# A change to a kernel

A Trainium2 kernel in raw Bass. Each change is traced through the code before it is run; then its result is given, and at the end why.

## The inputs

From the reference program:

~~~python
kernel_name = 'mk_flamingo_gated_d1_seqx_r8_8587a5'
~~~

The reference program's inputs, by name, type and shape:

~~~text
x: float32 [16, 256, 128]
ctx_1024: float32 [16, 1601, 128]
g_xattn: float32 [1]
g_ffn: float32 [1]
L0_xattn_Wk: float32 [128, 128]
L0_xattn_Wv: float32 [128, 128]
L0_xattn_bv: float32 [128]
L0_xattn_Wq: float32 [128, 128]
L0_xattn_bq: float32 [128]
L0_xattn_Wo: float32 [128, 128]
L0_xattn_bo: float32 [128]
L0_ffn_router_w: float32 [8, 128]
L0_ffn_expert_gate: float32 [8, 128, 256]
L0_ffn_expert_up: float32 [8, 128, 256]
L0_ffn_expert_down: float32 [8, 256, 128]
L0_ffn_shared_gate: float32 [128, 256]
L0_ffn_shared_up: float32 [128, 256]
L0_ffn_shared_down: float32 [256, 128]
~~~

## The kernel

This version passes the check below. Parts that the changes do not touch are left out, as marked.

~~~python
import concourse.bass as bass
from concourse import mybir
from contextlib import ExitStack
F32 = mybir.dt.float32
F32R = mybir.dt.float32r
I32 = mybir.dt.int32
U32 = mybir.dt.uint32
ALU = mybir.AluOpType
ACT = mybir.ActivationFunctionType
AX = mybir.AxisListType
def flamingo_layer(nc, x, ctx_t, ctx_n, ctx_tail, weights, bias_row, expert_gu, expert_down, shared_gu, shared_down, out):
    B, D, NK = ctx_t.shape
    T = x.shape[1] // 128
    NT = B * T
    E = expert_down.shape[0]
    FF = expert_down.shape[1]
    FC = FF // 128
    BANK = 512
    KC = -(-NK // 128)
    KF = NK // 128
    KR = NK - KF * 128
    SB = -(-NK // BANK)
    NKP = NK + NK % 2
    HALF = 2 * BANK
    SCALE = float(D) ** -0.5
    EPS = 1e-5
    REGION = NT + 1
    NJ = NT + E - 1
    SPARE = NJ - NT
    EMPTY = E + SPARE
    ROWS = (E * REGION + SPARE) * 128
    SLOTS = -(-NJ // 4) * 4
    EARLY = 16
    RETURN = 8
    ADDED = B // 2 - 1
    WARM = 8
    DEPTH = 4
    assert D == 128 and T == 2 and SB == 4 and KC - KF == 1 and B % 2 == 0 and B >= E + 6 and E % 2 == 0 and FC == 2 and EARLY % 2 == 0
    sorted_x = nc.dram_tensor("sorted_x", (ROWS, D + 1), F32).ap()
    token_y = nc.dram_tensor("token_y", ((NT + EMPTY) * 128, D), F32).ap()
    ctx = ExitStack()
    with ctx:
        def sb(name, shape, dt=F32):
            return ctx.enter_context(nc.sbuf_tensor(name, shape, dt))
        def pb(name, shape, dt=F32):
            return ctx.enter_context(nc.psum_tensor(name, shape, dt))
        X = sb("X", [128, B, T, D])
        ctx_raw = [sb(f"ctx_raw{i}", [128, NKP]) for i in range(2)]
        ctx_hi = [sb(f"ctx_hi{i}", [128, NKP], F32R) for i in range(2)]
        ctx_lo = [sb(f"ctx_lo{i}", [128, NKP], F32R) for i in range(2)]
        ctx_rows = [sb(f"ctx_rows{i}", [128, KC, D]) for i in range(2)]
        probs = [sb(f"probs{i}", [128, NK]) for i in range(T)]
        probs_t_all = sb("probs_t_all", [128, 2 * KC * T * 128])
        probs_t = [probs_t_all[:, i * KC * T * 128:(i + 1) * KC * T * 128].rearrange("p (c t q) -> p c t q", t=T, q=128)
                   for i in range(2)]
        y_token = probs_t_all[:, 0:NT * D].rearrange("p (n d) -> p n d", d=D)
        q_hi = [sb(f"q_hi{i}", [128, T * 128], F32R) for i in range(2)]
        q_lo = [sb(f"q_lo{i}", [128, T * 128], F32R) for i in range(2)]
        xn = sb("xn", [128, T, D])
        xn_t = sb("xn_t", [128, T * 128])
        o_t = sb("o_t", [128, T * 128])
        w_in = sb("w_in", [128, 4 * D + E + 2])
        w_q, w_k, w_v, w_o = (w_in[:, n * D:(n + 1) * D] for n in range(4))
        w_router = w_in[:, 4 * D:4 * D + E]
        b_q, b_v = (w_in[:, 4 * D + E + n:4 * D + E + n + 1] for n in range(2))
        row_in = sb("row_in", [128, D + 2])
        m_qk = sb("m_qk", [128, D])
        c_qk = sb("c_qk", [128, 1])
        w_vo = sb("w_vo", [128, D])
        b_vo = sb("b_vo", [128, D])
        b_v_cols = sb("b_v_cols", [128, 128])
        g_tanh = sb("g_tanh", [128, 2])
        ident = sb("ident", [128, 128])
        ones = sb("ones", [128, 128])
        empty = sb("empty", [128, EMPTY, D + 1])
        before = sb("before", [128, 128])
        powers = sb("powers", [128, 2, T])
        stats = sb("stats", [128, T, 6])
        mv = sb("mv", [128, 2, T, 2])
        rstd = sb("rstd", [128, 2, T])
        stats2 = sb("stats2", [128, T, 6])
        mv2 = sb("mv2", [128, 2, T, 2])
        rstd2 = sb("rstd2", [128, 2, T])
        mx = sb("mx", [128, 2, 2])
        neg_max = sb("neg_max", [128, 2])
        den = sb("den", [128, 2, T, 2])
        den_sum = sb("den_sum", [128, T])
        den_inv = sb("den_inv", [128, T])
        xn2 = [sb(f"xn2_{i}", [128, T, D]) for i in range(2)]
        xn2_new = sb("xn2_new", [128, T * 128])
        xn2_t = sb("xn2_t", [128, NT, 128])
        rank_i = sb("rank_i", [128, T, E], I32)
        rank_f = sb("rank_f", [128, T, E])
        region_i = sb("region_i", [128, T, E], I32)
        region_f = sb("region_f", [128, T, E])
        top = sb("top", [128, 2, T])
        tie = sb("tie", [128, T, E])
        first = sb("first", [128, T])
        onehot = sb("onehot", [128, 2, T, E])
        seen = sb("seen", [128, T, E])
        place = sb("place", [128, T, E])
        row_f = sb("row_f", [128, T])
        row_new = [sb(f"row_new{i}", [128, T], U32) for i in range(2)]
        e_top = sb("e_top", [128, 2, T])
        score = sb("score", [128, T])
        xs = [sb(f"xs{i}", [128, T, D + 1]) for i in range(2)]
        number_i = sb("number_i", [128, 2 * T], I32)
        empty_i = sb("empty_i", [128, EMPTY], I32)
        count_f = sb("count_f", [128, E])
        count_i = sb("count_i", [128, E], I32)
        tiles = sb("tiles", [128, E])
        tiles_end = sb("tiles_end", [128, E])
        up_to = sb("up_to", [128, E, E])
        up_to_tiles = sb("up_to_tiles", [128, E, E])
        slot_i = sb("slot_i", [128, SLOTS, 1], I32)
        slot_f = sb("slot_f", [128, SLOTS, 1])
        past = sb("past", [128, SLOTS, E])
        slot_expert = sb("slot_expert", [128, SLOTS])
        slot_base = sb("slot_base", [128, SLOTS])
        slot_tile = sb("slot_tile", [128, SLOTS])
        slot_tile_i = sb("slot_tile_i", [128, SLOTS], I32)
        slot_weight_i = sb("slot_weight_i", [128, SLOTS], I32)
        w_gu_hi = sb("w_gu_hi", [128, 2 * FF * (E + 1)], F32R)
        w_gu_lo = sb("w_gu_lo", [128, 2 * FF * (E + 1)], F32R)
        w_raw = [sb(f"w_raw{i}", [128, 2 * FF]) for i in range(2)]
        w_down = sb("w_down", [128, (E + 1) * FC * D])
        x_sorted = [sb(f"x_sorted{i}", [128, D + 1]) for i in range(DEPTH)]
        y_sorted = [probs[0][:, i * D:(i + 1) * D] for i in range(DEPTH)]
        numbers = sb("numbers", [128, SLOTS], U32)
        number_out = [sb(f"number_out{i}", [128, 1], U32) for i in range(DEPTH)]
        x_hi = [sb(f"x_hi{i}", [128, 128], F32R) for i in range(2)]
        x_lo = [sb(f"x_lo{i}", [128, 128], F32R) for i in range(2)]
        silu = [ctx_raw[0][:, i * FF:(i + 1) * FF] for i in range(2)]
        hid = [ctx_raw[0][:, (2 + i) * FF:(3 + i) * FF] for i in range(2)]
        hid_t = [ctx_raw[1][:, i * FF:(i + 1) * FF].rearrange("p (c q) -> p c q", c=FC) for i in range(2)]
        ps_s = pb("ps_s", [128, SB * BANK])
        ps_t = [pb(f"ps_t{i}", [128, BANK]) for i in range(2)]
        ps_o = pb("ps_o", [128, BANK])
        ps_q = pb("ps_q", [128, BANK])
        ps_place = ps_q[:, 256:256 + T * E].rearrange("p (t e) -> p t e", e=E)
        ps_logit = ps_q[:, 256 + T * E:256 + 2 * T * E].rearrange("p (t e) -> p t e", e=E)
        ps_count = ps_q[:, 256 + 2 * T * E:256 + 2 * T * E + E]
        ps_gu = [ps_s[:, 0:BANK], ps_s[:, BANK:2 * BANK]]
        ps_ht = [ps_s[:, 2 * BANK:3 * BANK], ps_s[:, 3 * BANK:4 * BANK]]
        ps_y = ps_t
        ps_x = [ps_q, ps_o]
        names = ("ld_x ld_x_rest ld_w ld_ffn pads_stored more_pads_stored zeros_stored "
                 "settled const_ready matrix_ready pad_ready gates_ready bias_cols fold_done fold_ready "
                 "scores_done max_part neg_max_ready exp_done turned_done pt_act pt_dve "
                 "stats_part stats_ready veps_ready rstd_ready xn_ready xt_done xt_ready "
                 "query_done q_hi_ready q_lo_ready ctx_hi_ready ctx_lo_ready pv_done o_ready proj_done "
                 "den_part den_ready x_bias_ready x2_ready stats2_part stats2_ready "
                 "veps2_ready rstd2_ready xn2_ready xn2_turned xn2_new_ready xn2_t_ready logits_done "
                 "rank_ready top_ready route_step onehot_ready seen_step seen_ready places_done place_step row_ready numbered numbers_kept number_ready returned "
                 "e_top_ready score_part score_ready xs_ready counted table_step table_ready "
                 "w_gu_in w_hi_ready w_lo_ready x_hi_ready x_lo_ready xs_turned gu_done silu_ready hid_ready hid_turned hid_t_ready down_done y_kept out_ready stored").split()
        S = {n: ctx.enter_context(nc.semaphore(n)) for n in names}
        def ring(name, n):
            return [ctx.enter_context(nc.semaphore(f"{name}{i}")) for i in range(n)]
        ctx_t_in = ring("ctx_t_in", 2)
        ctx_n_in = ring("ctx_n_in", 2)
        scattered = ring("scattered", 2)
        x_sorted_in = ring("x_sorted_in", DEPTH)
        y_out = ring("y_out", DEPTH)
        block = ctx.enter_context(nc.Block())
        def wait(eng, name, count):
            if type(count) is int and count <= 0:
                return
            eng.wait_ge(S[name] if type(name) is str else name, count)
        def settle(eng):
            eng.sem_inc(S["settled"], 1)
        def over_batches(eng, step, behind):
            def alone(b):
                step(b, b // 2, b % 2, lambda k: 0 <= b + k < B)
            for b in range(5):
                alone(b)
            with eng.Fori(2, 2 + E // 2) as i:
                step(2 * i + 1, i, 1, lambda k: True)
                step(2 * i + 2, i + 1, 0, lambda k: True)
            for b in range(5 + E, B + behind):
                alone(b)
        SEGMENTS = [(0, EARLY, 0, False), (EARLY, NJ, 0, True), (EARLY + NJ, NT - EARLY, EARLY, False)]
        def starting(b):
            return type(b) is int and b == 0
        def splits(b):
            return type(b) is not int or b == 4
        def over_items(eng, base, count, step):
            def alone(m):
                step(m, m // DEPTH, m % DEPTH, lambda k: 0 <= m + k < count)
            looped = (count - 1) // DEPTH - 2 if base else 0
            for m in range(2 * DEPTH):
                alone(m)
            if looped:
                with eng.Fori(2, 2 + looped) as i:
                    for k in range(DEPTH):
                        step(DEPTH * i + k, i, k, lambda n: True)
            for m in range(DEPTH * (2 + looped), count + 2):
                alone(m)
        def close_region(eng, e, done):
            n = eng.value_load(count_i[0:1, e:e + 1], min_val=0, max_val=NT * 128)
            eng.dma_start(sorted_x[bass.ds(n + e * REGION * 128, 128), :], empty[:, e, :]).then_inc(S[done], 16)
        @block.sync
        def _(sp):
# ... lines 204 to 207 left out
            def load_rows(b, par):
                sp.dma_start(ctx_rows[par][:, 0:KF, :], ctx_n[b]).then_inc(ctx_n_in[par], 16)
                sp.dma_start(ctx_rows[par][0:KR, KF, :], ctx_tail[b]).then_inc(ctx_n_in[par], 16)
# ... lines 211 to 217 left out
            def load_context(b, par):
                wait(sp, "ctx_lo_ready", b - 1)
                settle(sp)
                sp.dma_start(ctx_raw[par][:, 0:NK], ctx_t[b]).then_inc(ctx_t_in[par], 16)
                wait(sp, "pv_done", b - 1)
                settle(sp)
                load_rows(b, par)
# ... lines 225 to 227 left out
            sp.dma_start(w_raw[0][:, :], shared_gu).then_inc(S["w_gu_in"], 16)
            sp.dma_start(w_down[:, E * FC * D:].rearrange("f (c d) -> f c d", c=FC),
                         shared_down.rearrange("(c f) d -> f c d", c=FC)).then_inc(S["ld_ffn"], 16)
            with sp.Fori(0, E // 2) as i:
                for k in range(2):
# ... lines 233 to 238 left out
                    sp.dma_start(w_raw[1 - k][:, :], expert_gu[:, e, :]).then_inc(S["w_gu_in"], 16)
                    sp.dma_start(w_down[:, bass.ds(e * FC * D, FC * D)].rearrange("f (c d) -> f c d", c=FC),
                                 expert_down[e].rearrange("(c f) d -> f c d", c=FC)).then_inc(S["ld_ffn"], 16)
            for b in range(5 + E, B):
                load_context(b, b % 2)
# ... lines 244 to 252 left out
            def load_sorted(j, k):
                row = sp.value_load(slot_tile_i[0:1, bass.ds(j, 1)], min_val=0, max_val=ROWS // 128 - 1)
                sp.dma_start(x_sorted[k][:, :], sorted_x[bass.ds(row * 128, 128), :]).then_inc(x_sorted_in[k], 16)
            for j in range(DEPTH):
                load_sorted(j, j)
            def load_next(j, k):
                wait(sp, "numbers_kept", j + 1)
                settle(sp)
                load_sorted(j + DEPTH, k)
# ... lines 262 to 276 left out
        def _(pool):
            pool.memset(ident[:, :], 0.0).then_inc(S["const_ready"], 1)
            pool.memset(ones[:, :], 1.0).then_inc(S["const_ready"], 1)
            pool.memset(before[:, :], 1.0).then_inc(S["const_ready"], 1)
# ... lines 281 to 287 left out
            pool.wait_ge(S["const_ready"], 9)
            pool.affine_select(out=ident[:, :], in_=ident[:, :], compare_op=ALU.not_equal, fill=1.0, base=0,
                               pattern=[[-1, 128]], channel_multiplier=1).then_inc(S["matrix_ready"], 1)
            pool.affine_select(out=before[:, :], in_=before[:, :], compare_op=ALU.is_gt, fill=0.0, base=0,
                               pattern=[[1, 128]], channel_multiplier=-1).then_inc(S["matrix_ready"], 1)
            pool.sem_inc(S["w_lo_ready"], 1)
            def number_rows():
                pool.memset(empty[:, :, 0:D], 0.0).then_inc(S["numbered"], 1)
                for i in range(2):
                    pool.tensor_copy(xs[i][:, :, D:D + 1].rearrange("p t o -> p (t o)"),
                                     number_i[:, i * T:(i + 1) * T]).then_inc(S["numbered"], 1)
                pool.tensor_copy(empty[:, :, D:D + 1].rearrange("p n o -> p (n o)"), empty_i[:, :]).then_inc(S["numbered"], 1)
            def reciprocal_std(b, par):
                wait(pool, "stats_ready", b + 1)
                settle(pool)
                pool.tensor_scalar(mv[:, par, :, 1], mv[:, par, :, 1], EPS, None, ALU.add).then_inc(S["veps_ready"], 1)
                wait(pool, "veps_ready", b + 1)
                pool.tensor_tensor(rstd[:, par, :], mv[:, par, :, 1], powers[:, 0, :], ALU.pow).then_inc(S["rstd_ready"], 1)
            def reciprocal_std2(b, par):
                wait(pool, "stats2_ready", b + 1)
                settle(pool)
                pool.tensor_scalar(mv2[:, par, :, 1], mv2[:, par, :, 1], EPS, None, ALU.add).then_inc(S["veps2_ready"], 1)
                wait(pool, "veps2_ready", b + 1)
                pool.tensor_tensor(rstd2[:, par, :], mv2[:, par, :, 1], powers[:, 0, :], ALU.pow).then_inc(S["rstd2_ready"], 1)
            def low_part(b, par):
                wait(pool, "ctx_hi_ready", b + 1)
                pool.tensor_tensor(ctx_lo[par][:, 0:NK], ctx_raw[par][:, 0:NK], ctx_hi[par][:, 0:NK].bitcast(F32),
                                   ALU.subtract).then_inc(S["ctx_lo_ready"], 1)
            def split_low(n, par, e):
                cols = bass.ds(e * 2 * FF, 2 * FF)
                wait(pool, "w_hi_ready", n + 1)
                settle(pool)
                pool.tensor_tensor(w_gu_lo[:, cols], w_raw[par][:, :], w_gu_hi[:, cols].bitcast(F32),
                                   ALU.subtract).then_inc(S["w_lo_ready"], 1)
            def add_bias(b):
                wait(pool, "xn_ready", b + 1)
                settle(pool)
                pool.tensor_tensor(X[:, b, :, :], X[:, b, :, :],
                                   b_vo[:, :].rearrange("p (o d) -> p o d", o=1).to_broadcast([128, T, D]),
                                   ALU.add).then_inc(S["x_bias_ready"], 1)
# ... lines 328 to 350 left out
            def step(b, half, par, has):
                if has(-2):
                    reciprocal_std2(b - 2, par)
                if has(1) and not starting(b):
                    reciprocal_std(b + 1, 1 - par)
                    low_part(b + 1, 1 - par)
                    add_bias(b + 1)
                if has(-3):
                    scatter(b - 3, half + (par - 3) // 2, 1 - par)
                if splits(b):
                    split_low(b - 4, par, b - 5 if type(b) is not int else E)
# ... lines 362 to 372 left out
            def scatter_result(j, group, k):
                wait(pool, y_out[k], 16 * group)
                wait(pool, "numbers_kept", j + 1)
                settle(pool)
                pool.tensor_copy(number_out[k][:, :], numbers[:, bass.ds(j, 1)]).then_inc(S["number_ready"], 1)
                wait(pool, "number_ready", j + 1)
                wait(pool, "y_kept", EARLY + j + 1)
                settle(pool)
                pool.indirect_dma_start(token_y[:, :], bass.IndirectOffsetOnAxis(number_out[k][:, 0:1], 0),
                                        y_sorted[k][:, :], None).then_inc(y_out[k], 16)
# ... lines 383 to 390 left out
        def _(act):
            def high_part(b, half, par):
                wait(act, ctx_t_in[par], 16 * half + 16)
                wait(act, "scores_done", 2 * SB * (b - 1))
                act.activation(ctx_hi[par][:, 0:NK], ctx_raw[par][:, 0:NK], ACT.Copy).then_inc(S["ctx_hi_ready"], 1)
            def keep_xn_t(b):
                wait(act, "xt_done", b + 1)
                wait(act, "query_done", b)
                act.activation(xn_t[:, :], ps_q[:, 0:T * 128], ACT.Copy).then_inc(S["xt_ready"], 1)
            def query_high(b, par):
                wait(act, "query_done", b + 1)
                wait(act, "scores_done", 2 * SB * (b - 1))
                act.activation(q_hi[par][:, :], ps_q[:, T * 128:], ACT.Identity, bias=c_qk[:, 0:1]).then_inc(S["q_hi_ready"], 1)
            def exponentials(b, par, t, parts):
                tile = T * b + t
                if 0 in parts:
                    wait(act, "neg_max_ready", tile + 1)
                    wait(act, "turned_done", 4 * (tile - 1))
                for k in parts:
                    lo, hi = ((0, HALF), (HALF, NK))[k]
                    act.activation(probs[t][:, lo:hi], ps_s[:, lo:hi], ACT.Exp, bias=neg_max[:, t:t + 1],
                                   accum_out=den[:, par, t, k:k + 1]).then_inc(S["exp_done"], 1)
            def keep_turned(b, par, t, g):
                if t == 0:
                    wait(act, "pv_done", b - 1)
                wait(act, "turned_done", 4 * (T * b + t) + g + 1)
                act.activation(probs_t[par][:, 4 * g:4 * g + 4, t, :],
                               ps_t[0][:, :].rearrange("p (c q) -> p c q", c=4), ACT.Copy).then_inc(S["pt_act"], 1)
            def keep_o(b):
                wait(act, "pv_done", b + 1)
                wait(act, "proj_done", b)
                act.activation(o_t[:, :], ps_o[:, 0:T * 128], ACT.Copy).then_inc(S["o_ready"], 1)
            def keep_xn2_t(b):
                wait(act, "xn2_turned", b + 1)
                wait(act, "logits_done", b)
                act.activation(xn2_new[:, :], ps_q[:, 0:T * 128], ACT.Copy).then_inc(S["xn2_new_ready"], 1)
                act.activation(xn2_t[:, bass.ds(T * b, T), :], ps_q[:, 0:T * 128].rearrange("p (t q) -> p t q", t=T),
                               ACT.Copy).then_inc(S["xn2_t_ready"], 1)
            def exp_top(b, par):
                wait(act, "top_ready", b + 1)
                wait(act, "score_ready", b - 1)
                act.activation(e_top[:, par, :], top[:, par, :], ACT.Exp, scale=-1.0).then_inc(S["e_top_ready"], 1)
            def split_high(n, par, e):
                cols = bass.ds(e * 2 * FF, 2 * FF)
                wait(act, "w_gu_in", 16 * n + 16)
                settle(act)
                act.activation(w_gu_hi[:, cols], w_raw[par][:, :], ACT.Copy).then_inc(S["w_hi_ready"], 1)
# ... lines 438 to 479 left out
            def finish(m):
                if m == 5:
                    keep_xn2_t(B - 1)
                elif m == 8:
                    exp_top(B - 1, 1)
            for base, count, tile0, experts in SEGMENTS:
                def stage_high(m, j):
                    if type(m) is not int or m > 1:
                        wait(act, "gu_done", base + m - 1)
                    else:
                        wait(act, "gu_done", base)
                    if experts:
                        wait(act, "xs_turned", m + 1)
                        source = ps_x[j][:, 0:128]
                    else:
                        source = xn2_t[:, tile0 + m, :]
                    settle(act)
                    act.activation(x_hi[j][:, :], source, ACT.Copy).then_inc(S["x_hi_ready"], 1)
                for m in range(2):
                    stage_high(m, m)
                def item(m, group, k, has):
# ... lines 501 to 504 left out
                    if has(-1):
                        wait(act, "hid_turned", base + m)
                        act.activation(hid_t[1 - j][:, :, :], ps_ht[1 - j][:, 0:FF].rearrange("p (c q) -> p c q", c=FC),
                                       ACT.Copy).then_inc(S["hid_t_ready"], 1)
                    if has(2):
# ... lines 510 to 514 left out
        def _(dve):
# ... lines 516 to 519 left out
            def statistics(b, par):
                wait(dve, "stats_ready", b)
                settle(dve)
                for t in range(T):
                    last = dve.bn_stats(stats[:, t, :], X[:, b, t, :])
                last.then_inc(S["stats_part"], 1)
                wait(dve, "stats_part", b + 1)
                wait(dve, "xn_ready", b - 1)
                settle(dve)
                for t in range(T):
                    last = dve.bn_aggr(mv[:, par, t, :], stats[:, t, :])
                last.then_inc(S["stats_ready"], 1)
            def normalize(b, par):
                wait(dve, "rstd_ready", b + 1)
                wait(dve, "xt_done", b)
                for t in range(T):
                    last = dve.tensor_scalar(xn[:, t, :], X[:, b, t, :], mv[:, par, t, 0:1], rstd[:, par, t:t + 1],
                                             ALU.subtract, ALU.mult)
                last.then_inc(S["xn_ready"], 1)
            def part_max(b, t, k):
                tile = T * b + t
                lo, hi = ((0, HALF), (HALF, NK))[k]
                wait(dve, "scores_done", SB * tile + 2 * k + 2)
                dve.tensor_reduce(mx[:, t, k:k + 1], ps_s[:, lo:hi], AX.X, ALU.max, negate=True).then_inc(S["max_part"], 1)
                if k == 1:
                    wait(dve, "max_part", 2 * tile + 2)
                    dve.tensor_tensor(neg_max[:, t:t + 1], mx[:, t, 0:1], mx[:, t, 1:2], ALU.min).then_inc(S["neg_max_ready"], 1)
            def keep_turned(b, par, t, g):
                if t == 0:
                    wait(dve, "pv_done", b - 1)
                wait(dve, "turned_done", 4 * (T * b + t) + g + 1)
                if g == 1:
                    dve.tensor_copy(probs_t[par][:, 4:8, t, :], ps_t[1][:, :].rearrange("p (c q) -> p c q", c=4)).then_inc(S["pt_dve"], 1)
                else:
                    dve.tensor_copy(probs_t[par][0:KR, KF, t, :], ps_t[1][0:KR, 0:128]).then_inc(S["pt_dve"], 1)
            def query_low(b, par):
                wait(dve, "q_hi_ready", b + 1)
                dve.scalar_tensor_tensor(out=q_lo[par][:, :], in0=ps_q[:, T * 128:], scalar=c_qk[:, 0:1],
                                         in1=q_hi[par][:, :].bitcast(F32), op0=ALU.add, op1=ALU.subtract).then_inc(S["q_lo_ready"], 1)
            def result(b, par):
# ... lines 560 to 567 left out
                for t in range(T):
                    last = dve.scalar_tensor_tensor(out=X[:, b, t, :], in0=ps_o[:, (T + t) * 128:(T + t + 1) * 128],
                                                    scalar=den_inv[:, t:t + 1], in1=X[:, b, t, :], op0=ALU.mult, op1=ALU.add)
                last.then_inc(S["x2_ready"], 1)
            def statistics2(b, par):
                wait(dve, "x2_ready", b + 1)
                wait(dve, "stats2_ready", b)
                settle(dve)
                for t in range(T):
                    last = dve.bn_stats(stats2[:, t, :], X[:, b, t, :])
                last.then_inc(S["stats2_part"], 1)
                wait(dve, "stats2_part", b + 1)
                wait(dve, "xn2_ready", b - 1)
                settle(dve)
                for t in range(T):
                    last = dve.bn_aggr(mv2[:, par, t, :], stats2[:, t, :])
                last.then_inc(S["stats2_ready"], 1)
            def normalize2(b, par):
                wait(dve, "rstd2_ready", b + 1)
                wait(dve, "xn2_turned", b - 1)
                wait(dve, "xs_ready", b - 1)
                for t in range(T):
                    last = dve.tensor_scalar(xn2[par][:, t, :], X[:, b, t, :], mv2[:, par, t, 0:1], rstd2[:, par, t:t + 1],
                                             ALU.subtract, ALU.mult)
                last.then_inc(S["xn2_ready"], 1)
            def bcast(v):
                return v.rearrange("p (t o) -> p t o", o=1).to_broadcast([128, T, E])
            def find_top(b, par):
                wait(dve, "logits_done", b + 1)
                wait(dve, "e_top_ready", b - 1)
                dve.tensor_reduce(top[:, par, :], ps_logit, AX.X, ALU.max).then_inc(S["top_ready"], 1)
                wait(dve, "top_ready", b + 1)
                wait(dve, "route_step", 3 * b)
                dve.tensor_tensor(tie[:, :, :], ps_logit, bcast(top[:, par, :]), ALU.is_equal).then_inc(S["route_step"], 1)
            def choose(b, par):
                wait(dve, "route_step", 3 * b + 1)
                dve.tensor_tensor(tie[:, :, :], tie[:, :, :], rank_f[:, :, :], ALU.mult).then_inc(S["route_step"], 1)
                wait(dve, "route_step", 3 * b + 2)
                dve.tensor_reduce(first[:, :], tie[:, :, :], AX.X, ALU.max).then_inc(S["route_step"], 1)
                wait(dve, "route_step", 3 * b + 3)
                dve.tensor_tensor(onehot[:, par, :, :], tie[:, :, :], bcast(first[:, :]), ALU.is_equal).then_inc(S["onehot_ready"], 1)
                wait(dve, "onehot_ready", b + 1)
                wait(dve, "seen_step", b)
                dve.tensor_tensor(seen[:, 1, :], seen[:, 0, :], onehot[:, par, 0, :], ALU.add).then_inc(S["seen_ready"], 1)
            def add_region(b):
                wait(dve, "places_done", b + 1)
                wait(dve, "xn2_t_ready", b + 2 if type(b) is not int or b < B - 2 else b + 1)
                dve.tensor_tensor(place[:, :, :], ps_place, region_f[:, :, :], ALU.add).then_inc(S["place_step"], 1)
            def find_place(b, half, par):
                wait(dve, "place_step", 3 * b + 1)
                dve.tensor_tensor(place[:, :, :], place[:, :, :], onehot[:, par, :, :], ALU.mult).then_inc(S["place_step"], 1)
                wait(dve, "place_step", 3 * b + 2)
                dve.tensor_reduce(row_f[:, :], place[:, :, :], AX.X, ALU.add).then_inc(S["place_step"], 1)
                wait(dve, "place_step", 3 * b + 3)
                wait(dve, scattered[par], 16 * T * half)
                dve.tensor_copy(row_new[par][:, :], row_f[:, :]).then_inc(S["row_ready"], 1)
                dve.tensor_tensor(seen[:, 0, :], seen[:, 1, :], onehot[:, par, 1, :], ALU.add).then_inc(S["seen_step"], 1)
                wait(dve, "row_ready", b + 1)
                settle(dve)
            def step(b, half, par, has):
                if has(-2):
                    result(b - 2, par)
                    statistics2(b - 2, par)
                if has(0):
                    part_max(b, 0, 0)
                if has(-1):
                    keep_turned(b - 1, 1 - par, 1, 1)
                if has(0):
                    part_max(b, 0, 1)
                if has(-2):
                    normalize2(b - 2, par)
                if type(b) is int and b == 1:
                    dve.wait_ge(S["ld_x_rest"], 16)
                if starting(b):
                    query_low(1, 1)
                elif has(1):
                    statistics(b + 1, 1 - par)
                if has(-1):
                    keep_turned(b - 1, 1 - par, 1, 3)
                if has(1) and not starting(b):
                    normalize(b + 1, 1 - par)
                if has(-3):
                    add_region(b - 3)
                if has(0):
                    part_max(b, 1, 0)
                    keep_turned(b, par, 0, 1)
                if has(-2):
                    find_top(b - 2, par)
                if has(0):
                    part_max(b, 1, 1)
                    keep_turned(b, par, 0, 3)
                if has(-3):
                    find_place(b - 3, half + (par - 3) // 2, 1 - par)
                if has(-2):
                    choose(b - 2, par)
                if has(1) and not starting(b):
                    query_low(b + 1, 1 - par)
            dve.wait_ge(S["ld_x"], 16)
            statistics(0, 0)
            normalize(0, 0)
            dve.wait_ge(S["ld_w"], 16 * 2)
            dve.tensor_copy(b_v_cols[:, :], b_v.to_broadcast([128, 128])).then_inc(S["bias_cols"], 1)
            dve.wait_ge(S["fold_done"], 1)
            dve.tensor_scalar(m_qk[:, :], ps_o[:, 0:128], SCALE, None, ALU.mult).then_inc(S["fold_ready"], 1)
            dve.tensor_scalar(c_qk[:, :], ps_o[:, 384:385], SCALE, None, ALU.mult).then_inc(S["fold_ready"], 1)
            dve.wait_ge(S["ctx_hi_ready"], 1)
            dve.tensor_tensor(ctx_lo[0][:, 0:NK], ctx_raw[0][:, 0:NK], ctx_hi[0][:, 0:NK].bitcast(F32),
                              ALU.subtract).then_inc(S["ctx_lo_ready"], 1)
            query_low(0, 0)
            statistics(1, 1)
            dve.wait_ge(S["gates_ready"], 1)
            dve.tensor_scalar(w_vo[:, :], ps_o[:, 128:256], g_tanh[:, 0:1], None, ALU.mult).then_inc(S["fold_ready"], 1)
            dve.tensor_tensor(b_vo[:, :], ps_o[:, 256:384], row_in[:, 0:D], ALU.add).then_inc(S["bias_cols"], 1)
            dve.wait_ge(S["bias_cols"], 2)
            dve.tensor_scalar(b_vo[:, :], b_vo[:, :], g_tanh[:, 0:1], None, ALU.mult).then_inc(S["fold_ready"], 1)
            normalize(1, 1)
            dve.wait_ge(S["matrix_ready"], 3)
            dve.tensor_copy(rank_f[:, :, :], rank_i[:, :, :]).then_inc(S["rank_ready"], 1)
            dve.tensor_copy(region_f[:, :, :], region_i[:, :, :]).then_inc(S["rank_ready"], 1)
            dve.tensor_copy(slot_f[:, :, :], slot_i[:, :, :]).then_inc(S["rank_ready"], 1)
            dve.wait_ge(S["rank_ready"], 3)
            dve.tensor_tensor(up_to[:, :, :], rank_f[:, 0, :].rearrange("p (o f) -> p o f", o=1).to_broadcast([128, E, E]),
                              rank_f[:, 0, :].rearrange("p (e o) -> p e o", o=1).to_broadcast([128, E, E]),
                              ALU.is_ge).then_inc(S["rank_ready"], 1)
            dve.wait_ge(S["rank_ready"], 4)
            over_batches(dve, step, 1)
            steps = [0]
            def table(op):
                wait(dve, "table_step", steps[0])
                op().then_inc(S["table_step"], 1)
                steps[0] += 1
            def by_slot(v):
                return v.to_broadcast([128, SLOTS, E])
            def by_expert(v):
                return v.rearrange("p (o e) -> p o e", o=1).to_broadcast([128, SLOTS, E])
            def slots(v):
                return v.rearrange("p (j o) -> p j o", o=1)
            def count_tiles():
                dve.tensor_copy(count_i[:, :], ps_count).then_inc(S["table_ready"], 1)
                table(lambda: dve.tensor_copy(count_f[:, :], ps_count))
                table(lambda: dve.scalar_tensor_tensor(out=past[:, :, :], in0=by_slot(slot_f[:, :, :]), scalar=128.0,
                                                       in1=by_expert(count_f[:, :]), op0=ALU.mult, op1=ALU.is_lt))
            def sum_tiles():
                table(lambda: dve.tensor_reduce(tiles[:, :], past[:, :, :].rearrange("p j e -> p e j"), AX.X, ALU.add))
                table(lambda: dve.tensor_tensor(up_to_tiles[:, :, :], up_to[:, :, :],
                                                tiles[:, :].rearrange("p (o e) -> p o e", o=1).to_broadcast([128, E, E]), ALU.mult))
                table(lambda: dve.tensor_reduce(tiles_end[:, :], up_to_tiles[:, :, :], AX.X, ALU.add))
            def find_experts():
                table(lambda: dve.tensor_tensor(past[:, :, :], by_slot(slot_f[:, :, :]), by_expert(tiles_end[:, :]), ALU.is_ge))
                table(lambda: dve.tensor_reduce(slot_expert[:, :], past[:, :, :], AX.X, ALU.add))
            def sum_before():
                table(lambda: dve.tensor_tensor(past[:, :, :], past[:, :, :], by_expert(tiles[:, :]), ALU.mult))
                table(lambda: dve.tensor_reduce(slot_base[:, :], past[:, :, :], AX.X, ALU.add))
            def find_tiles():
                table(lambda: dve.scalar_tensor_tensor(out=slot_tile[:, :], in0=slot_expert[:, :], scalar=float(REGION),
                                                       in1=slot_base[:, :], op0=ALU.mult, op1=ALU.subtract))
                table(lambda: dve.tensor_tensor(slot_tile[:, :], slot_tile[:, :], slot_f[:, :, :].rearrange("p j o -> p (j o)"), ALU.add))
                table(lambda: dve.tensor_scalar(slot_expert[:, :], slot_expert[:, :], float(E - 1), None, ALU.min))
                dve.wait_ge(S["table_step"], steps[0])
                dve.tensor_copy(slot_tile_i[:, :], slot_tile[:, :]).then_inc(S["table_ready"], 1)
                dve.tensor_copy(slot_weight_i[:, :], slot_expert[:, :]).then_inc(S["table_ready"], 1)
            def finish(m):
                if m == 1:
                    result(B - 1, 1)
                    statistics2(B - 1, 1)
                elif m == 2:
                    add_region(B - 2)
                    find_place(B - 2, B // 2 - 1, 0)
                elif m == 3:
                    normalize2(B - 1, 1)
                elif m == 7:
                    find_top(B - 1, 1)
                    choose(B - 1, 1)
                elif m == 10:
                    dve.wait_ge(S["counted"], 1)
                    add_region(B - 1)
                    find_place(B - 1, B // 2 - 1, 1)
                elif m == 11:
                    count_tiles()
                elif m == 12:
                    sum_tiles()
                elif m == 13:
                    find_experts()
                elif m == 14:
                    sum_before()
                elif m == 15:
                    find_tiles()
            x_tiles = X[:, :, :, :].rearrange("p b t d -> p (b t) d")
            def stage_shared(n, tile, j):
                wait(dve, "x_hi_ready", n + 1)
                settle(dve)
                dve.tensor_tensor(x_lo[j][:, :], xn2_t[:, tile, :], x_hi[j][:, :].bitcast(F32), ALU.subtract).then_inc(S["x_lo_ready"], 1)
            def stage_sorted(n, m, j, k):
                wait(dve, "x_hi_ready", n + 1)
                settle(dve)
                dve.tensor_tensor(x_lo[j][:, :], ps_x[j][:, 0:128], x_hi[j][:, :].bitcast(F32), ALU.subtract).then_inc(S["x_lo_ready"], 1)
                dve.tensor_copy(numbers[:, bass.ds(m, 1)], x_sorted[k][:, D:D + 1]).then_inc(S["numbers_kept"], 1)
            def add_experts(i):
                wait(dve, "returned", 16)
                wait(dve, "y_kept", NJ + 2 * T * (i + 1))
                settle(dve)
                rows = X[:, bass.ds(2 * i, 2), :, :].rearrange("p b t d -> p (b t) d")
                dve.tensor_tensor(rows, rows, y_token[:, bass.ds(2 * T * i, 2 * T), :], ALU.add).then_inc(S["out_ready"], 1)
            def feed_forward(base, count, tile0, experts, adds):
                def item(m, group, k, has):
                    j = k % 2
                    if has(0):
                        wait(dve, "silu_ready", base + m + 1)
                        dve.tensor_tensor(hid[j][:, :], ps_gu[j][:, FF:2 * FF], silu[j][:, :], ALU.mult).then_inc(S["hid_ready"], 1)
                    if has(2):
                        if experts:
                            stage_sorted(base + m + 2, m + 2, j, (k + 2) % DEPTH)
                        else:
                            stage_shared(base + m + 2, tile0 + m + 2, j)
                    if has(-2):
                        wait(dve, "down_done", base + m - 1)
                        if experts:
                            wait(dve, y_out[(k - 2) % DEPTH], 16 * (group + (k - 2) // DEPTH))
                            dve.tensor_scalar(y_sorted[(k - 2) % DEPTH][:, :], ps_y[j][:, 0:D], g_tanh[:, 1:2], None,
                                              ALU.mult).then_inc(S["y_kept"], 1)
                        else:
                            settle(dve)
                            dve.scalar_tensor_tensor(out=x_tiles[:, tile0 + m - 2, :], in0=ps_y[j][:, 0:D], scalar=g_tanh[:, 1:2],
                                                     in1=x_tiles[:, tile0 + m - 2, :], op0=ALU.mult,
                                                     op1=ALU.add).then_inc(S["y_kept"], 1)
                    if base == 0:
                        finish(m)
                    if adds and (type(m) is not int or RETURN <= m < RETURN + ADDED):
                        add_experts(m - RETURN)
                for m in range(2):
                    if experts:
                        stage_sorted(base + m, m, m, m)
                    else:
                        stage_shared(base + m, tile0 + m, m)
                over_items(dve, base, count, item)
            feed_forward(*SEGMENTS[0], False)
            feed_forward(*SEGMENTS[1], False)
            feed_forward(*SEGMENTS[2], True)
            for i in range(ADDED, B // 2):
                add_experts(i)
        @block.tensor
        def _(pe):
            pe.wait_ge(S["const_ready"], 9)
            for n in range(WARM):
                pe.matmul(ps_s[:, 0:128], ones[:, :], ones[:, :], start=True, stop=True)
            def turn_x(b):
                wait(pe, "xn_ready", b + 1)
                wait(pe, "q_lo_ready", b)
                wait(pe, "route_step", 3 * (b - 3) + 1)
                for t in range(T):
                    last = pe.transpose(ps_q[:, t * 128:(t + 1) * 128], xn[:, t, :], ident[:, :])
                last.then_inc(S["xt_done"], 1)
            def query(b):
                wait(pe, "xt_ready", b + 1)
                pe.matmul(ps_q[:, T * 128:], m_qk[:, :], xn_t[:, :], start=True, stop=True).then_inc(S["query_done"], 1)
            def scores(b, par, t, k):
                tile = T * b + t
                if t == 0 and k == 0:
                    wait(pe, "ctx_lo_ready", b + 1)
                    wait(pe, "q_lo_ready", b + 1)
                if k % 2 == 0:
                    wait(pe, "exp_done", 2 * (tile - 1) + k // 2 + 1)
                cols = slice(k * BANK, min((k + 1) * BANK, NKP))
                qs = slice(t * 128, (t + 1) * 128)
                o = ps_s[:, cols]
                pe.matmul(o, q_hi[par][:, qs], ctx_hi[par][:, cols], start=True, stop=False)
                pe.matmul(o, q_hi[par][:, qs], ctx_lo[par][:, cols], start=False, stop=False)
                pe.matmul(o, q_lo[par][:, qs], ctx_hi[par][:, cols], start=False, stop=True).then_inc(S["scores_done"], 1)
            def turn_probs(b, t, g):
                tile = T * b + t
                if g % 2 == 0:
                    wait(pe, "exp_done", 2 * tile + g // 2 + 1)
                wait(pe, "pt_act" if g % 2 == 0 else "pt_dve", 2 * tile + g // 2)
                for c in range(4 * g, min(4 * g + 4, KC)):
                    n = min(128, NK - c * 128)
                    last = pe.transpose(ps_t[g % 2][0:n, (c % 4) * 128:(c % 4 + 1) * 128],
                                        probs[t][:, c * 128:c * 128 + n], ident[:, :])
                last.then_inc(S["turned_done"], 1)
            def weigh(b, half, par, chunks):
                tile = T * b + 1
                for c in chunks:
                    if c == 0:
                        wait(pe, ctx_n_in[par], 32 * half + 32)
                        wait(pe, "x2_ready", b)
                    if c % 4 == 0:
                        wait(pe, "pt_act" if c % 8 == 0 else "pt_dve", 2 * tile + c // 8 + 1)
                    n = min(128, NK - c * 128)
                    last = pe.matmul(ps_o[:, 0:T * 128], ctx_rows[par][0:n, c, :],
                                     probs_t[par][0:n, c, :, :].rearrange("p t q -> p (t q)"), start=(c == 0), stop=(c == KC - 1))
                if chunks[-1] == KC - 1:
                    last.then_inc(S["pv_done"], 1)
            def project(b):
                wait(pe, "o_ready", b + 1)
                for t in range(T):
                    last = pe.matmul(ps_o[:, (T + t) * 128:(T + t + 1) * 128], o_t[:, t * 128:(t + 1) * 128], w_vo[:, :],
                                     start=True, stop=True)
                last.then_inc(S["proj_done"], 1)
            def flat(v):
                return v.rearrange("p t e -> p (t e)")
            def places(b, par):
                wait(pe, "seen_ready", b + 1)
                pe.matmul(flat(ps_place), ones[:, :], flat(seen[:, :, :]), start=True, stop=False)
                pe.matmul(flat(ps_place), before[:, :], flat(onehot[:, par, :, :]), start=False, stop=True).then_inc(S["places_done"], 1)
            def turn_xn2(b, par):
                wait(pe, "xn2_ready", b + 1)
                for t in range(T):
                    last = pe.transpose(ps_q[:, t * 128:(t + 1) * 128], xn2[par][:, t, :], ident[:, :])
                last.then_inc(S["xn2_turned"], 1)
            def logits(b):
                wait(pe, "xn2_new_ready", b + 1)
                wait(pe, "xn2_t_ready", b + 1)
                wait(pe, "place_step", 3 * (b - 1) + 1)
                for t in range(T):
                    last = pe.matmul(ps_logit[:, t, :], xn2_new[:, t * 128:(t + 1) * 128], w_router, start=True, stop=True)
                last.then_inc(S["logits_done"], 1)
            def step(b, half, par, has):
                earlier = half + (par - 1) // 2
                for k in range(SB):
                    if has(0):
                        scores(b, par, 0, k)
                    if k == 0 and has(-2):
                        project(b - 2)
                    if k < 3 and has(-1):
                        turn_probs(b - 1, 1, k)
                if starting(b):
                    turn_x(1)
                    query(1)
                if has(-1):
                    weigh(b - 1, earlier, 1 - par, range(0, 4))
                    turn_probs(b - 1, 1, 3)
                    weigh(b - 1, earlier, 1 - par, range(4, 6))
                if has(-3):
                    places(b - 3, 1 - par)
                if has(-2):
                    turn_xn2(b - 2, par)
                for k in range(SB):
                    if has(0):
                        scores(b, par, 1, k)
                        turn_probs(b, 0, k)
                    if k == 1 and has(-2):
                        logits(b - 2)
                if has(1) and not starting(b):
                    turn_x(b + 1)
                if has(-1):
                    weigh(b - 1, earlier, 1 - par, range(6, 9))
                if has(1) and not starting(b):
                    query(b + 1)
                if has(-1):
                    weigh(b - 1, earlier, 1 - par, range(9, KC))
            pe.wait_ge(S["matrix_ready"], 3)
            turn_x(0)
            pe.wait_ge(S["ld_w"], 16 * 2)
            pe.wait_ge(S["bias_cols"], 1)
            pe.matmul(ps_o[:, 0:128], w_q, w_k, start=True, stop=True)
            pe.matmul(ps_o[:, 384:385], w_k, b_q, start=True, stop=True)
            pe.matmul(ps_o[:, 128:256], w_v, w_o, start=True, stop=True)
            pe.matmul(ps_o[:, 256:384], b_v_cols[:, :], w_o, start=True, stop=True).then_inc(S["fold_done"], 1)
            pe.wait_ge(S["fold_ready"], 2)
            query(0)
            over_batches(pe, step, 1)
            def finish(m):
                if m == 0:
                    project(B - 1)
                elif m == 1:
                    places(B - 2, 0)
                elif m == 4:
                    turn_xn2(B - 1, 1)
                elif m == 6:
                    logits(B - 1)
                elif m == 9:
                    places(B - 1, 1)
                    pe.matmul(ps_count, ones[:, :], seen[:, 1, :], start=True, stop=False)
                    pe.matmul(ps_count, ones[:, :], onehot[:, 1, 1, :], start=False, stop=True).then_inc(S["counted"], 1)
            pe.wait_ge(S["ld_ffn"], 16 * (1 + E))
            pe.wait_ge(S["w_lo_ready"], 2 + E)
            def turn_sorted(base, m, k, group):
                wait(pe, x_sorted_in[k], 16 * group + 16)
                wait(pe, "x_lo_ready", base + m - 1)
                pe.transpose(ps_x[k % 2][:, 0:128], x_sorted[k][:, 0:D], ident[:, :]).then_inc(S["xs_turned"], 1)
            expert_of = {n: pe.alloc_register(f"expert_of{n}") for n in range(-2, DEPTH)}
            for n in range(DEPTH):
                pe.reg_mov(expert_of[n], 0)
            for base, count, _, experts in SEGMENTS:
                snapped = {}
                def weights(k):
                    if not experts:
                        return E
                    if k in snapped:
                        return snapped[k]
                    return pe.snap(expert_of[k], min_val=0, max_val=E - 1)
                def item(m, group, k, has):
                    j = k % 2
                    if k == 0:
                        snapped.clear()
                    if has(0):
                        e = snapped[k] = weights(k)
                        wait(pe, "x_lo_ready", base + m + 1)
                        wait(pe, "hid_ready", base + m - 1)
                        if experts:
                            settle(pe)
                        cols = bass.ds(e * 2 * FF, 2 * FF)
                        pe.matmul(ps_gu[j], x_hi[j][:, :], w_gu_hi[:, cols], start=True, stop=False)
                        pe.matmul(ps_gu[j], x_hi[j][:, :], w_gu_lo[:, cols], start=False, stop=False)
                        pe.matmul(ps_gu[j], x_lo[j][:, :], w_gu_hi[:, cols], start=False, stop=True).then_inc(S["gu_done"], 1)
                    if experts and k == DEPTH - 1:
                        for n in (-2, -1):
                            pe.reg_mov(expert_of[n], expert_of[n + DEPTH])
                        if has(1):
                            pe.load([expert_of[n] for n in range(DEPTH)], slot_weight_i[0:1, bass.ds(m + 1, DEPTH)])
                    if has(-1):
                        wait(pe, "hid_ready", base + m)
                        for c in range(FC):
                            last = pe.transpose(ps_ht[1 - j][:, c * 128:(c + 1) * 128], hid[1 - j][:, c * 128:(c + 1) * 128], ident[:, :])
                        last.then_inc(S["hid_turned"], 1)
                    if experts and has(2):
                        turn_sorted(base, m + 2, (k + 2) % DEPTH, group + (k + 2) // DEPTH)
                    if has(-2):
                        e = weights(k - 2)
                        wait(pe, "hid_t_ready", base + m - 1)
                        wait(pe, "y_kept", base + m - 3 if type(m) is not int or m > 2 else base)
                        if experts:
                            settle(pe)
                        for c in range(FC):
                            last = pe.matmul(ps_y[j][:, 0:D], hid_t[j][:, c, :], w_down[:, bass.ds((e * FC + c) * D, D)],
                                             start=(c == 0), stop=(c == FC - 1))
                        last.then_inc(S["down_done"], 1)
                    if base == 0:
                        finish(m)
                if experts:
                    pe.wait_ge(S["table_ready"], 3)
                    pe.load([expert_of[n] for n in range(DEPTH)], slot_weight_i[0:1, 0:DEPTH])
                    for m in range(2):
                        turn_sorted(base, m, m, 0)
                over_items(pe, base, count, item)
def kernel(**inputs):
    import numpy as np
    import concourse.bacc as bacc
    from concourse.bass_utils import run_bass_kernel_spmd as run
    g = {k: np.asarray(v) for k, v in inputs.items()}
    ctx = g["ctx_1024"]
    B, NK, D = ctx.shape
    full = NK // 128 * 128
    arrays = {
        "x": g["x"],
        "ctx_t": ctx.transpose(0, 2, 1),
        "ctx_n": ctx[:, :full].reshape(B, full // 128, 128, D).transpose(0, 2, 1, 3),
        "ctx_tail": ctx[:, full:],
        "weights": np.concatenate([g["L0_xattn_Wq"], g["L0_xattn_Wk"], g["L0_xattn_Wv"], g["L0_xattn_Wo"].T,
                                   g["L0_ffn_router_w"].T, g["L0_xattn_bq"][:, None], g["L0_xattn_bv"][:, None]], axis=1),
        "bias_row": np.concatenate([g["L0_xattn_bo"], g["g_xattn"], g["g_ffn"]]),
        "expert_gu": np.concatenate([g["L0_ffn_expert_gate"], g["L0_ffn_expert_up"]], axis=2).transpose(1, 0, 2),
        "expert_down": g["L0_ffn_expert_down"],
        "shared_gu": np.concatenate([g["L0_ffn_shared_gate"], g["L0_ffn_shared_up"]], axis=1),
        "shared_down": g["L0_ffn_shared_down"],
    }
    arrays = {k: np.ascontiguousarray(v) for k, v in arrays.items()}
    nc = bacc.Bacc("TRN2", target_bir_lowering=False, num_devices=1)
    args = [nc.dram_tensor(k, v.shape, mybir.dt.from_np(v.dtype), kind="ExternalInput").ap() for k, v in arrays.items()]
    out = nc.dram_tensor("out", g["x"].shape, F32, kind="ExternalOutput").ap()
    flamingo_layer(nc, *args, out)
    return run(nc, [arrays], core_ids=[0]).results[0]["out"]
~~~

## The check

Each version is built for the chip and then run in the instruction-level simulator with its race detector on. The run must end, and the outputs must be finite and agree with the reference within bounds. A version can fail by a data race, a semaphore race, a deadlock, NaN or inf, wrong values, a read of memory that it has not written, or a refusal by the build. The simulator fills memory that was never written with NaN and refuses most reads of bytes that still belong to an earlier tile.

## Change 1, to the kernel above

~~~diff
--- before.py
+++ after.py
@@ -742,15 +742,15 @@
                     dve.wait_ge(S["counted"], 1)
                     add_region(B - 1)
                     find_place(B - 1, B // 2 - 1, 1)
+                elif m == 10:
+                    count_tiles()
                 elif m == 11:
-                    count_tiles()
+                    sum_tiles()
                 elif m == 12:
-                    sum_tiles()
+                    find_experts()
                 elif m == 13:
-                    find_experts()
+                    sum_before()
                 elif m == 14:
-                    sum_before()
-                elif m == 15:
                     find_tiles()
             x_tiles = X[:, :, :, :].rearrange("p b t d -> p (b t) d")
             def stage_shared(n, tile, j):
~~~

### Trace

1. The diff has one hunk, inside DVE's `finish(m)`.
   - It adds a branch `elif m == 10: count_tiles()` after the branch ending in `find_place(B - 1, B // 2 - 1, 1)`.
   - `sum_tiles` moves from m 12 to 11, `find_experts` from 13 to 12, `sum_before` from 14 to 13 and `find_tiles` from 15 to 14; the m 15 branch goes.
   - Buffers: `count_i`, `count_f`, `past`, `tiles`, `up_to_tiles`, `tiles_end`, `slot_expert`, `slot_base`, `slot_tile`, `slot_tile_i`, `slot_weight_i`. PSUM: `ps_count` in `ps_q`. Semaphores: `table_step`, `table_ready`.

2. First branch: does `count_tiles()` run at m = 10? The chain now reads `elif m == 10: dve.wait_ge(S["counted"], 1) ... find_place(...)` and then `elif m == 10: count_tiles()`. The first of two equal tests takes the value, and the second is reached only when m is not 10. `finish` is called with Python ints here: segment 0 has base 0, so `looped = ... if base else 0` is 0 and the items run m = 0..7, then 8..17. Hence `count_tiles()` is emitted at no m, and no other printed line calls it.

3. What goes missing with it:
   - `dve.tensor_copy(count_i[:, :], ps_count).then_inc(S["table_ready"], 1)`.
   - The copy into `count_f`, with `table_step` 0 to 1.
   - The `scalar_tensor_tensor(out=past...)`, with `table_step` 1 to 2.

   Could the host counter break? `table` waits on `steps[0]`, which counts emitted calls only. `sum_tiles` therefore starts at 0, and its three waits are 0 (skipped by `count <= 0`), 1 and 2. The `table_step` chain stays consistent; no wait on it hangs.

4. m = 11: `sum_tiles` issues `dve.tensor_reduce(tiles[:, :], past[:, :, :].rearrange("p j e -> p e j"), AX.X, ALU.add)`. Who writes `past` before it? The printed writers are `count_tiles` (absent), `find_experts` (m = 12) and `sum_before` (m = 13). `past` is its own SBUF tensor from `sb("past", [128, SLOTS, E])`, with no alias over it in the printed allocations. The Pool setup at lines 281 to 287 is left out; nothing printed shows a fill of `past` there. So the read of all SLOTS * E elements on 128 partitions has no write in front of it. Under the simulator those bytes are NaN fill.

5. Does DVE reach this read, or does something hang sooner? At m = 10 it needs `counted` 1, given by PE at its m = 9 through `pe.matmul(ps_count, ...).then_inc(S["counted"], 1)`. PE in segment 0 has `experts` False and waits on no `table_ready`; its wait for 3 stands before segment 1. At m = 11 DVE also needs `silu_ready` 12 and `down_done` 10, which belong to segment 0's unchanged pipeline. DVE therefore gets to the `tensor_reduce` while segment 0 still flows.

6. The table after that: `tiles` is multiplied by `up_to` into `up_to_tiles`, which feeds `tiles_end`, and `past` is then rewritten by an `is_ge` against `tiles_end`. At m = 13 `past` is multiplied by `tiles`, and `slot_base` takes the sum. `slot_tile` is then formed from `slot_base` and copied to int32 as `slot_tile_i`, which SP loads with bounds 0 to `ROWS // 128 - 1`. A wrong `tiles` would spread through these.

7. `table_ready`: the printed increments are one in `count_tiles` (gone) and two in `find_tiles` at m = 14. Before, the total was 3; now it is 2. PE's `pe.wait_ge(S["table_ready"], 3)` before segment 1 is not met by any printed increment, so PE would stop there for ever, and segment 1 with it. This comes after PE's 18 items of segment 0 and well after DVE's m = 11.

8. `close_region` does `eng.value_load(count_i[0:1, e:e + 1], ...)`. Its callers and waits are in left-out lines. `count_i` has no writer left, so this too would read unwritten bytes, if its wait lets it through; that wait is not guessed at.

9. Remaining moves: with `count_tiles` in place, one item earlier would be harmless in order, since it would stand behind the wait for `counted`, and each `table` call waits on `table_step`, as `find_tiles` does before the int copies. PSUM is less used now, as the reads of `ps_count` are gone. No new operand shape or engine rule is involved.

10. Weighing: two certain faults follow from the dead branch. The first met is DVE's reduction over `past` at m = 11, a read of memory never written; the missing third `table_ready` increment would hang PE later. The unwritten read could instead be reported as NaN, since its bytes are NaN fill. The forecast is a failure, first as a read of unwritten memory.

Verdict before the run: it reads memory that it has not written, or goes out of bounds (chance of passing: 2 in 100).

### Result

The version read memory that it had not written, or went out of bounds.

~~~text
RuntimeError: Attempt to read data for sbuf tensor past (id: 80) accessed memory that's uninitialized
~~~

## Trying a fix

Steps 2 to 4 found this: the second `elif m == 10:` is dead, so the message's `past` is unwritten when `sum_tiles` reduces it at m = 11. `count_tiles()` must run at m = 10, inside the first branch, which also restores step 7's third `table_ready` increment.

~~~diff
--- before.py
+++ after.py
@@ -743,5 +743,4 @@
                     add_region(B - 1)
                     find_place(B - 1, B // 2 - 1, 1)
-                elif m == 10:
                     count_tiles()
                 elif m == 11:
~~~

`count_tiles()` now follows `find_place` at m = 10, behind the wait for `counted`, so `past`, `count_f` and `count_i` are written before their readers, and `table_ready` reaches 3 again. The `table_step` chain stays in its old order. PE writes `ps_q` next in segment 1, after its wait for 3. The remaining risk is a left-out reader of `count_i` that relied on the later item, since `table_ready` 1 now comes sooner. Chance of passing: 94 in 100.

The patched version passed the check.

The run confirms that the merged m = 10 branch suffices: all five table calls run, each one item earlier as the change intended, and no race or hang appears. The patch cures the fault and gives nothing up. The forecast's "before their readers" rests, for `count_i`, on left-out callers of `close_region`; the pass found no fault there. The patched version was not run on a chip.

## Why change 1 failed

The rule is Python's own, visible in the code: only the first true branch of an `elif` chain runs. Before the change each branch of `finish` tested a different m, so none could shadow another.

A chip would be harmed as well. The tile counts would come from stale bytes, and the printed increments of `table_ready` fall from 3 to 2, so `pe.wait_ge(S["table_ready"], 3)` would not be met by them (not run).

The trace in hindsight. The forecast was right. Step 2 decided it, and step 4 followed the missing write to the first read of `past`. The result settles the doubt in step 4 about the left-out Pool setup: no line there fills all that is read of `past`. The missing third `table_ready` increment of step 7 was not reached; the printed increments support it, and the patched version has all three again. Step 9's remark that an earlier `count_tiles` would be harmless in order is borne out by the patched version, which passed with it one item earlier. Step 8 depends on left-out callers of `close_region`, so what they would have met in the failing version stays open.

To carry over. When a change renumbers the branches of an `elif` chain, check each new test against the earlier ones for a duplicate, then list the writes and semaphore increments that a dead branch no longer emits.
